# Two transformer layers: causal attention, int8 linear, gated feed-forward and layer norms

A Trainium2 kernel in raw Bass, and a series of changes to it. Each change is traced through the code, then its result is given.

The kernel runs two layers over two batches of 1024 tokens: causal attention with 16 heads and a residual layer norm in each, followed by an int8-quantised linear in the first and a gated feed-forward in the second. The tensor engine fills two PSUM banks in `ring` item by item and raises `filled`; the scalar engine drains items marked "A" and raises `hi_done`, and the vector engine drains items marked "D" and raises `lo_done`. Inside the head loops the tensor engine also writes scores into `s_ps`, `negate` moves them into `probs` with the row maximum, the scalar engine applies the exponential, and the transposed probabilities are multiplied by `v_stage` into `o_ps`. The sync engine loads inputs and stages per-head operands by DMA, and gpsimd builds the identity and the mask. Order between engines comes from explicit semaphore waits; the counts for `ring` items are recounted through `take` in each engine that uses them.

## The inputs

The reference program's inputs, by name, type and shape:

~~~text
L0_attn_x: float32 [2, 1024, 128]
L0_attn_wq: float32 [1024, 128]
L0_attn_wk: float32 [1024, 128]
L0_attn_wv: float32 [1024, 128]
L0_attn_wo: float32 [128, 1024]
L0_ffn_weight_q: int8 [128, 128]
L0_ffn_weight_scale: float32 [128]
L0_ffn_bias: float32 [128]
L1_attn_Wqkv_w: float32 [3072, 128]
L1_attn_Wqkv_b: float32 [3072]
L1_attn_Wo_w: float32 [128, 1024]
L1_attn_Wo_b: float32 [128]
L1_attn_ghost: float32 [16]
L1_ffn_w1_w: float32 [512, 128]
L1_ffn_w1_s: float32 [512]
L1_ffn_w2_w: float32 [512, 128]
L1_ffn_w2_s: float32 [512]
L1_ffn_h1_w: float32 [512, 512]
L1_ffn_h1_s: float32 [512]
L1_ffn_h2_w: float32 [512, 512]
L1_ffn_h2_s: float32 [512]
L1_ffn_w3_w: float32 [128, 512]
L1_ffn_w3_s: float32 [128]
~~~

## The kernel

This version passes the check below.

~~~python
from contextlib import ExitStack
import concourse.bass as bass
from concourse import mybir
F32 = mybir.dt.float32
F32R = mybir.dt.float32r
F16 = mybir.dt.float16
BF16 = mybir.dt.bfloat16
I32 = mybir.dt.int32
ALU = mybir.AluOpType
ACT = mybir.ActivationFunctionType
AX = mybir.AxisListType
P = 128
B, S = 2, 1024
H, D = 16, 64
T = B * S // P
TB = S // P
E = H * D
HID = 512
NC = HID // P
VW = 2 * D + 2
BANK = 512
SCALE = D ** -0.5
MASKED = -1.0e30
LN_EPS = 1e-5
Q_EPS = 1e-6
ROUND = 12582912.0
V_TOP = 16384.0
STEP_ITEMS = []
for _i in range(TB):
    _items = [("p", _i, j, min(j + 4, _i + 1)) for j in range(0, _i + 1, 4)]
    if _i in (2, 3):
        _items.append(("y", _i - 2, 0, 0))
    STEP_ITEMS.append(_items)
HEAD_ITEMS = sum(len(x) for x in STEP_ITEMS)
assert HEAD_ITEMS % 2 == 0
Y_LAST = [it[:2] for x in STEP_ITEMS for it in x].index(("y", 1))
STEPS = H * TB
def layers_kernel(nc, a, out):
    with ExitStack() as ctx:
        def sb(name, shape, dt=F32):
            return ctx.enter_context(nc.sbuf_tensor(name, shape, dt))
        def sem(name):
            return ctx.enter_context(nc.semaphore(name))
        ident = sb("ident", [P, P])
        ident_bf = sb("ident_bf", [P, P], BF16)
        mask = sb("mask", [P, S])
        x_tok = sb("x_tok", [P, T, P])
        z_tok = sb("z_tok", [P, T, P])
        xT_hi = sb("xT_hi", [P, T * P], F32R)
        xT_lo = sb("xT_lo", [P, T * P], F32R)
        a_all = sb("a_all", [P, H, 2, P], F32R)
        a_stage = sb("a_stage", [P, 2, 2, P], F32R)
        wvT_hi = sb("wvT_hi", [P, E], F32R)
        wvT_lo = sb("wvT_lo", [P, E], F32R)
        woT = sb("woT", [P, TB, P])
        v_flat = sb("v_all", [P, H * TB * VW], F16)
        v_all = v_flat[:, :].rearrange("p (h t w) -> p h t w", h=H, t=TB)
        v_stage_flat = sb("v_stage", [P, 2 * TB * VW], F16)
        v_stage = v_stage_flat[:, :].rearrange("p (a t w) -> p a t w", a=2, t=TB)
        v_tmp = sb("v_tmp", [P, 2, BANK])
        y_hi = sb("y_hi", [P, 2, S], F32R)
        y_lo = sb("y_lo", [P, 2, S], F32R)
        probs = sb("probs", [P, 2, S])
        pT_hi = sb("pT_hi", [P, 2, BANK], F16)
        pT_lo = sb("pT_lo", [P, 2, BANK], F16)
        o_all = sb("o_all", [P, TB, E])
        w_nat = sb("w_nat", [P, 4, TB, P])
        bv_bc = sb("bv_bc", [P, E])
        bo_bc = sb("bo_bc", [P, P])
        bq_nat = sb("bq_nat", [P, TB])
        y_bias = sb("y_bias", [P, H])
        y_bias_stage = sb("y_bias_stage", [P, 2])
        ghost_bc = sb("ghost_bc", [P, H])
        neg_max = sb("neg_max", [P, 2])
        tops = sb("tops", [P, 3])
        tops_all = sb("tops_all", [P, 3])
        v_bound = sb("v_bound", [P, 2])
        v_scale = sb("v_scale", [P, 2])
        l_ghost = sb("l_ghost", [P, 4])
        l_inv = sb("l_inv", [P, 4])
        bn = sb("bn", [P, T, 6])
        mv = sb("mv", [P, T, 2])
        var_e = sb("var_e", [P, T])
        std = sb("std", [P, T])
        rstd = sb("rstd", [P, T])
        newt = sb("newt", [P, T])
        q_amax = sb("q_amax", [P, T])
        q_scale = sb("q_scale", [P, T])
        q_inv = sb("q_inv", [P, T])
        wq8 = sb("wq8", [P, P], I32)
        wq_bf = sb("wq_bf", [P, P], BF16)
        wqT_bf = sb("wqT_bf", [P, P], BF16)
        ws_bc = sb("ws_bc", [P, P])
        fb_bc = sb("fb_bc", [P, P])
        s3_bc = sb("s3_bc", [P, P])
        s_col = sb("s_col", [P, 4, NC])
        xq_bf = v_stage_flat[:, 0:T * P].bitcast(BF16)
        xqT = sb("xqT", [P, T * P], BF16)
        flat_o = o_all[:, :, :].rearrange("p t e -> p (t e)")
        flat_v = v_flat[:, :].bitcast(F32)
        SIZES = [("w1", NC, 1), ("w2", NC, 1), ("h1", NC, NC), ("h2", NC, NC), ("w3", 1, NC)]
        nat, wT, at = {}, {}, 0
        for name, rows, cols in SIZES:
            n = rows * cols * P
            nat[name] = flat_o[:, at:at + n].rearrange("p (r f) -> p r f", r=rows)
            wT[name] = flat_v[:, at:at + n].rearrange("p (c o) -> p c o", c=cols)
            at += n
        h_a = flat_o[:, at:at + NC * BANK].rearrange("p (c n) -> p c n", c=NC)
        h_b = probs[:, :, :].rearrange("p a n -> p (a n)").rearrange("p (c n) -> p c n", c=NC)
        oT = probs[:, :, :].rearrange("p a (c n) -> p a c n", c=TB)
        gate = v_tmp
        ring = [ctx.enter_context(nc.psum_tensor(f"ring{i}", [P, BANK], F32)) for i in range(2)]
        s_ps = [ctx.enter_context(nc.psum_tensor(f"scores{i}", [P, 2, BANK], F32)) for i in range(2)]
        o_ps = [ctx.enter_context(nc.psum_tensor(f"o_ps{i}", [P, BANK], F32)) for i in range(2)]
        x_in = sem("x_in")
        att_w = [sem(f"att_w{i}") for i in range(2)]
        small_w = sem("small_w")
        column_w = sem("column_w")
        ffn_w = sem("ffn_w")
        consts = sem("consts")
        pool_chain = sem("pool_chain")
        filled = sem("filled")
        hi_done = sem("hi_done")
        lo_done = sem("lo_done")
        pre_done = sem("pre_done")
        scores_done = sem("scores_done")
        neg_done = sem("neg_done")
        exp_done = sem("exp_done")
        o_done = sem("o_done")
        o_free = sem("o_free")
        a_staged = [sem(f"a_staged{i}") for i in range(2)]
        v_staged = [sem(f"v_staged{i}") for i in range(2)]
        chain = sem("chain")
        tops_ready = sem("tops_ready")
        tops_reduced = sem("tops_reduced")
        var_ready = sem("var_ready")
        std_ready = sem("std_ready")
        x_ready = sem("x_ready")
        xq_ready = sem("xq_ready")
        scale_ready = sem("scale_ready")
        stored = sem("stored")
        block = ctx.enter_context(nc.Block())
        class Count:
            def __init__(self):
                self.item = self.hi = self.lo = 0
                self.ends = []
        def take(c, who):
            n = c.item
            c.item += 1
            if "A" in who:
                c.hi += 1
            if "D" in who:
                c.lo += 1
            c.ends.append((lo_done, c.lo) if "D" in who else (hi_done, c.hi))
            return n
        def bank_free(eng, c, n):
            if n >= 2:
                eng.wait_ge(*c.ends[n - 2])
        def skip_loop(c):
            n = H * HEAD_ITEMS
            for _ in range(n):
                take(c, "AD")
        def attention_items(layer):
            for j in range(4):
                yield "a", j, "AD"
            if layer:
                for j in range(2):
                    yield "yb", j, "D"
            for j in range(2):
                yield "wv", j, "AD"
            for j in range(2):
                yield "wo", j, "D"
            for j in range(4):
                yield "xT", j, "AD"
        def batch_items(b):
            for t in range(TB):
                for half in range(2):
                    yield "v", (b, t, half), "AD"
        def out_items(b):
            yield "oT", (b, 0, 0), "A"
            yield "oT", (b, 0, 1), "D"
            for t in range(TB):
                if t + 1 < TB:
                    yield "oT", (b, t + 1, 0), "A"
                    yield "oT", (b, t + 1, 1), "D"
                yield "proj", (b, t), "D"
        def quant_items():
            yield "wq", 0, "D"
            for j in range(4):
                yield "xq", j, "A"
            for j in range(4):
                yield "ql", j, "D"
        def ffn_items():
            for name, rows, cols in SIZES:
                for c in range(cols):
                    yield "fw", (name, rows, c), "A"
            for j in range(4):
                yield "fxT", j, "A"
            for n in range(4):
                for c in range(NC):
                    yield "g", (n, c), "A"
                    yield "u", (n, c), "D"
                for c in range(NC):
                    yield "m1", (n, c), "A"
                for c in range(NC):
                    yield "m2", (n, c), "A"
                yield "m3", (n, 0), "D"
        def a_heads(j):
            return [j % 2 + 2 * (4 * (j // 2) + k) for k in range(4)]
        fxT = w_nat[:, 0:2, :, :].rearrange("p a t e -> p (a t e)")
        @block.sync
        def _(sp):
            def load(dst, src, s, scattered=False):
                sp.dma_start(dst, src, allow_slow_non_contiguous=scattered).then_inc(s, 16)
            def raw(x):
                return x.bitcast(F32)
            def weights(layer):
                if layer == 0:
                    ws = [a["L0_attn_wq"], a["L0_attn_wk"], a["L0_attn_wv"]]
                    wo = a["L0_attn_wo"]
                else:
                    ws = [a["L1_attn_Wqkv_w"][E * i:E * (i + 1), :] for i in range(3)]
                    wo = a["L1_attn_Wo_w"]
                for i, w in enumerate(ws):
                    load(w_nat[:, i, :, :], w.rearrange("(c p) e -> p c e", p=P), att_w[layer])
                load(w_nat[:, 3, :, :], wo.rearrange("h (c e) -> h c e", c=TB), att_w[layer])
            def row(v):
                return v.rearrange("(o n) -> o n", o=1)
            load(x_tok[:, :, :], a["L0_attn_x"].rearrange("b (t p) e -> p (b t) e", p=P), x_in)
            weights(0)
            load(wq8[:, :], a["L0_ffn_weight_q"], small_w)
            load(ws_bc[:, :], row(a["L0_ffn_weight_scale"]).to_broadcast([P, P]), small_w)
            load(fb_bc[:, :], row(a["L0_ffn_bias"]).to_broadcast([P, P]), small_w)
            bias = a["L1_attn_Wqkv_b"]
            load(bv_bc[:, :], row(bias[2 * E:3 * E]).to_broadcast([P, E]), small_w)
            load(bo_bc[:, :], row(a["L1_attn_Wo_b"]).to_broadcast([P, P]), small_w)
            load(ghost_bc[:, :], row(a["L1_attn_ghost"]).to_broadcast([P, H]), small_w)
            load(s3_bc[:, :], row(a["L1_ffn_w3_s"]).to_broadcast([P, P]), small_w)
            load(bq_nat[:, :], bias[0:E].rearrange("(c p) -> p c", p=P), column_w, scattered=True)
            for i, name in enumerate(("w1_s", "w2_s", "h1_s", "h2_s")):
                load(s_col[:, i, :], a[f"L1_ffn_{name}"].rearrange("(c p) -> p c", p=P), column_w, scattered=True)
            c = Count()
            sp.wait_ge(consts, 4)
            sp.wait_ge(o_free, 2)
            for layer in range(2):
                for kind, _, who in attention_items(layer):
                    take(c, who)
                    if kind == "wo":
                        weights_used = c.item
                if layer == 0:
                    sp.wait_ge(filled, weights_used)
                    sp.wait_ge(tops_ready, 1)
                    weights(1)
                for b in range(B):
                    f = layer * B + b
                    sp.wait_ge(hi_done, c.hi)
                    sp.wait_ge(lo_done, c.lo)
                    for g in range(2):
                        load(raw(a_stage[:, g, :, :]), raw(a_all[:, g, :, :]), a_staged[g])
                        load(y_bias_stage[:, g:g + 1], y_bias[:, g:g + 1], a_staged[g])
                    for _, _, who in batch_items(b):
                        take(c, who)
                    sp.wait_ge(hi_done, c.hi)
                    sp.wait_ge(lo_done, c.lo)
                    for g in range(2):
                        load(v_stage[:, g, :, :], v_all[:, g, :, :], v_staged[g])
                    with sp.Fori(0, H // 2 - 1) as k:
                        for u in range(2):
                            sp.wait_ge(o_done, k * 4 + (2 * H * f + 2 * u + 1))
                            load(raw(a_stage[:, u, :, :]), raw(a_all[:, bass.ds(k * 2 + (u + 2), 1), :, :]
                                                               .rearrange("p o a e -> p (o a) e")), a_staged[u])
                            load(y_bias_stage[:, u:u + 1], y_bias[:, bass.ds(k * 2 + (u + 2), 1)], a_staged[u])
                            sp.wait_ge(o_done, k * 4 + (2 * H * f + 2 * u + 2))
                            load(v_stage[:, u, :, :], v_all[:, bass.ds(k * 2 + (u + 2), 1), :, :]
                                 .rearrange("p o t w -> p (o t) w"), v_staged[u])
                    sp.wait_ge(o_done, 2 * H * f + 2 * (H - 2) + 1)
                    load(raw(a_stage[:, 0, :, :]), raw(a_all[:, 0, :, :]), a_staged[0])
                    load(y_bias_stage[:, 0:1], y_bias[:, 0:1], a_staged[0])
                    for _ in range(2):
                        take(c, "AD")
                    skip_loop(c)
                    for _, _, who in out_items(b):
                        take(c, who)
                if layer == 0:
                    for _, _, who in quant_items():
                        take(c, who)
            sp.wait_ge(hi_done, c.hi)
            sp.wait_ge(lo_done, c.lo)
            for name, rows, cols in SIZES:
                w = a[f"L1_ffn_{name}_w"]
                load(nat[name], w.rearrange("(r p) f -> p r f", p=P), ffn_w)
            sp.wait_ge(x_ready, 4)
            load(out.rearrange("b (t p) e -> p (b t) e", p=P), x_tok[:, :, :], stored)
            sp.wait_ge(stored, 16)
        @block.gpsimd
        def _(pool):
            nc.gpsimd.memset(ident[:, :], 0.0).then_inc(pool_chain, 1)
            nc.gpsimd.memset(mask[:, :], 0.0).then_inc(pool_chain, 1)
            nc.gpsimd.memset(v_all[:, :, :, D:D + 2], 1.0).then_inc(consts, 1)
            pool.wait_ge(pool_chain, 2)
            nc.gpsimd.affine_select(out=ident[:, :], in_=ident[:, :], compare_op=ALU.not_equal, fill=1.0,
                                    base=0, pattern=[[-1, P]], channel_multiplier=1).then_inc(consts, 1)
            tri = mask[:, S - P:S]
            nc.gpsimd.affine_select(out=tri, in_=tri, compare_op=ALU.is_ge, fill=MASKED,
                                    base=0, pattern=[[-1, P]], channel_multiplier=1).then_inc(consts, 1)
            pool.wait_ge(consts, 3)
            nc.gpsimd.tensor_copy(ident_bf[:, :], ident[:, :]).then_inc(consts, 1)
            for layer in range(2):
                pool.wait_ge(tops_ready, layer + 1)
                nc.gpsimd.partition_all_reduce(tops_all[:, :], tops[:, :], P,
                                               bass.bass_isa.ReduceOp.max).then_inc(tops_reduced, 1)
        @block.tensor
        def _(pe):
            c = Count()
            mm = nc.tensor.matmul
            pe.wait_ge(consts, 4)
            def three(dst, w_hi, w_lo, m_hi, m_lo):
                mm(dst, w_hi, m_lo, start=True, stop=False)
                mm(dst, w_lo, m_hi, start=False, stop=False)
                return mm(dst, w_hi, m_hi, start=False, stop=True)
            def item(kind, w, who):
                n = take(c, who)
                bank_free(pe, c, n)
                ps = ring[n % 2]
                if kind == "a":
                    for k, h in enumerate(a_heads(w)):
                        r = slice(D * (h % 2), D * (h % 2) + D)
                        last = mm(ps[:, P * k:P * k + P], w_nat[r, 0, h // 2, :], w_nat[r, 1, h // 2, :],
                                  start=True, stop=True)
                elif kind == "yb":
                    r = slice(D * w, D * w + D)
                    for k in range(TB):
                        last = mm(ps[:, k:k + 1], w_nat[r, 1, k, :], bq_nat[r, k:k + 1], start=True, stop=True)
                elif kind in ("wv", "wo"):
                    for k in range(4):
                        last = nc.tensor.transpose(ps[:, P * k:P * k + P],
                                                   w_nat[:, 2 if kind == "wv" else 3, 4 * w + k, :], ident[:, :])
                elif kind in ("xT", "fxT"):
                    for k in range(4):
                        last = nc.tensor.transpose(ps[:, P * k:P * k + P], x_tok[:, 4 * w + k, :], ident[:, :])
                elif kind == "v":
                    b, t, half = w
                    tok = slice((b * TB + t) * P, (b * TB + t + 1) * P)
                    hf = slice(half * BANK, (half + 1) * BANK)
                    last = three(ps[:, :], xT_hi[:, tok], xT_lo[:, tok], wvT_hi[:, hf], wvT_lo[:, hf])
                elif kind == "oT":
                    b, t, half = w
                    for k in range(4):
                        last = nc.tensor.transpose(ps[:, P * k:P * k + P],
                                                   o_all[:, t, (4 * half + k) * P:(4 * half + k + 1) * P], ident[:, :])
                elif kind == "proj":
                    b, t = w
                    for k in range(TB):
                        last = mm(ps[:, 0:P], oT[:, t % 2, k, :], woT[:, k, :], start=(k == 0), stop=(k == TB - 1))
                elif kind == "wq":
                    last = nc.tensor.transpose(ps[:, 0:P // 2].bitcast(BF16), wq_bf[:, :], ident_bf[:, :])
                elif kind == "xq":
                    for k in range(4):
                        last = nc.tensor.transpose(ps[:, 64 * k:64 * k + 64].bitcast(BF16),
                                                   xq_bf[:, (4 * w + k) * P:(4 * w + k + 1) * P], ident_bf[:, :])
                elif kind == "ql":
                    for k in range(4):
                        t = 4 * w + k
                        last = mm(ps[:, P * k:P * k + P], xqT[:, t * P:(t + 1) * P], wqT_bf[:, :], start=True, stop=True)
                elif kind == "fw":
                    name, rows, col = w
                    for r in range(rows):
                        last = nc.tensor.transpose(ps[:, P * r:P * r + P], nat[name][:, r, col * P:(col + 1) * P],
                                                   ident[:, :])
                elif kind in ("g", "u"):
                    n_tok, cc = w
                    last = mm(ps[:, :], wT["w1" if kind == "g" else "w2"][:, 0, cc * P:(cc + 1) * P],
                              fxT[:, n_tok * BANK:(n_tok + 1) * BANK], start=True, stop=True)
                elif kind in ("m1", "m2"):
                    src = h_a if kind == "m1" else h_b
                    for k in range(NC):
                        last = mm(ps[:, :], wT["h1" if kind == "m1" else "h2"][:, k, w[1] * P:(w[1] + 1) * P],
                                  src[:, k, :], start=(k == 0), stop=(k == NC - 1))
                elif kind == "m3":
                    for t in range(4):
                        for k in range(NC):
                            last = mm(ps[:, t * P:(t + 1) * P], h_a[:, k, t * P:(t + 1) * P], wT["w3"][:, k, :],
                                      start=(k == 0), stop=(k == NC - 1))
                last.then_inc(filled, 1)
                return n
            def scores(i, slot, p):
                width = P * (i + 1)
                for lo in range(0, width, BANK):
                    n = max(min(BANK, width - lo), 2 * P)
                    last = three(s_ps[slot][:, lo // BANK, 0:n], y_hi[:, p, i * P:(i + 1) * P],
                                 y_lo[:, p, i * P:(i + 1) * P], keys_hi[:, lo:lo + n], keys_lo[:, lo:lo + n])
                last.then_inc(scores_done, 1)
            def y_part(ps, j, p):
                return three(ps, a_stage[:, p, 0, :], a_stage[:, p, 1, :], keys_hi[:, j * BANK:(j + 1) * BANK],
                             keys_lo[:, j * BANK:(j + 1) * BANK])
            def values(it, m, slot, k, u, f, base_lo):
                _, i, j0, j1 = it
                dst = o_ps[i // 4]
                c0 = (i % 4) * (D + 1)
                pe.wait_ge(lo_done, k * (2 * HEAD_ITEMS) + (base_lo + m + 1))
                if i % 4 == 0 and j0 == 0:
                    pe.wait_ge(o_free, k * 4 + (2 * H * f + 2 * u + i // 4 + 1))
                for j in range(j0, j1):
                    ph = pT_hi[:, slot, (j - j0) * P:(j - j0 + 1) * P]
                    pl = pT_lo[:, slot, (j - j0) * P:(j - j0 + 1) * P]
                    v = v_stage[:, u, j, :]
                    mm(dst[:, c0:c0 + D + 1], ph, v[:, 0:D + 1], start=(j == 0), stop=False)
                    mm(dst[:, c0:c0 + D], ph, v[:, D + 2:VW], start=False, stop=False)
                    last = mm(dst[:, c0:c0 + D + 1], pl, v[:, 0:D + 1], start=False, stop=(j == i))
                if i % 4 == 3 and j1 == i + 1:
                    last.then_inc(o_done, 1)
            for layer in range(2):
                pe.wait_ge(att_w[layer], 64)
                if layer == 0:
                    pe.wait_ge(x_in, 16)
                for kind, w, who in attention_items(layer):
                    if kind == "yb" and w == 0:
                        pe.wait_ge(column_w, 16 * 5)
                    if kind == "xT" and w == 0 and layer:
                        pe.wait_ge(x_ready, 2)
                    item(kind, w, who)
                pe.wait_ge(hi_done, c.hi)
                pe.wait_ge(lo_done, c.lo)
                for b in range(B):
                    f = layer * B + b
                    keys_hi = xT_hi[:, b * S:(b + 1) * S]
                    keys_lo = xT_lo[:, b * S:(b + 1) * S]
                    for kind, w, who in batch_items(b):
                        item(kind, w, who)
                    pe.wait_ge(a_staged[0], 32 * (9 * f + 1))
                    for j in range(2):
                        n = take(c, "AD")
                        bank_free(pe, c, n)
                        last = y_part(ring[n % 2][:, :], j, 0)
                        last.then_inc(filled, 1)
                    pe.wait_ge(lo_done, c.lo)
                    if f:
                        pe.wait_ge(neg_done, (STEPS + 1) * f)
                    scores(0, 0, 0)
                    scores(1, 1, 0)
                    base_lo, base_item = c.lo, c.item
                    with pe.Fori(0, H // 2) as k:
                        for u in range(2):
                            m = u * HEAD_ITEMS
                            pending = None
                            pe.wait_ge(v_staged[u], k * 16 + 16 * (8 * f + 1))
                            for i in range(TB):
                                pe.wait_ge(exp_done, k * 16 + ((STEPS + 1) * f + u * 8 + i + 1))
                                for it in STEP_ITEMS[i]:
                                    slot = (base_item + m) % 2
                                    ps = ring[slot]
                                    pe.wait_ge(lo_done, k * (2 * HEAD_ITEMS) + (base_lo + m - 1))
                                    if it[0] == "y":
                                        if it[1] == 0:
                                            pe.wait_ge(a_staged[1 - u], k * 32 + 32 * ((8 * f + 1) if u == 0 else (9 * f + 2)))
                                        last = y_part(ps[:, :], it[1], 1 - u)
                                        last.then_inc(filled, 1)
                                    else:
                                        for j in range(it[2], it[3]):
                                            last = nc.tensor.transpose(ps[:, (j - it[2]) * P:(j - it[2] + 1) * P],
                                                                       probs[:, i % 2, j * P:(j + 1) * P], ident[:, :])
                                        last.then_inc(filled, 1)
                                    if pending is not None:
                                        values(*pending, k, u, f, base_lo)
                                        pending = None
                                    if it[0] == "p":
                                        pending = (it, m, slot)
                                    m += 1
                                nxt = (i + 2) % TB
                                if i + 2 == TB:
                                    pe.wait_ge(lo_done, k * (2 * HEAD_ITEMS) + (base_lo + u * HEAD_ITEMS + Y_LAST + 1))
                                pe.wait_ge(neg_done, k * 16 + ((STEPS + 1) * f + u * 8 + i + 1))
                                scores(nxt, i % 2, u if i + 2 < TB else 1 - u)
                            values(*pending, k, u, f, base_lo)
                    skip_loop(c)
                    for kind, w, who in out_items(b):
                        if kind == "oT" and w[1] == 0 and w[2] == 0:
                            pe.wait_ge(o_free, 2 + 2 * H * (f + 1))
                        if kind == "proj":
                            pe.wait_ge(hi_done, c.hi - (1 if w[1] + 1 < TB else 0))
                            pe.wait_ge(lo_done, c.lo - (1 if w[1] + 1 < TB else 0))
                        item(kind, w, who)
                if layer == 0:
                    pe.wait_ge(xq_ready, 2)
                    for kind, w, who in quant_items():
                        if kind == "ql" and w == 0:
                            pe.wait_ge(hi_done, c.hi)
                            pe.wait_ge(lo_done, c.lo)
                        item(kind, w, who)
            pe.wait_ge(ffn_w, 16 * len(SIZES))
            for kind, w, who in ffn_items():
                if kind == "fxT" and w == 0:
                    pe.wait_ge(x_ready, 3)
                if kind in ("g", "m1", "m2", "m3") and w[1] == 0:
                    pe.wait_ge(hi_done, c.hi)
                    pe.wait_ge(lo_done, c.lo)
                item(kind, w, who)
        @block.scalar
        def _(act):
            c = Count()
            copy = ACT.Copy
            def item(kind, w, who, layer=0):
                n = take(c, who)
                if "A" not in who:
                    return
                act.wait_ge(filled, n + 1)
                ps = ring[n % 2]
                func, scale, src = copy, 1.0, ps[:, :]
                if kind == "a":
                    h0 = a_heads(w)[0]
                    dst = a_all[:, h0:h0 + 7:2, 0, :]
                    src = ps[:, :].rearrange("p (k e) -> p k e", k=4)
                elif kind == "wv":
                    dst = wvT_hi[:, w * BANK:(w + 1) * BANK]
                elif kind == "xT":
                    dst = xT_hi[:, w * BANK:(w + 1) * BANK]
                elif kind == "v":
                    b, t, half = w
                    if t == 0 and half == 0:
                        act.wait_ge(scale_ready, layer + 1)
                    if layer:
                        act.wait_ge(pre_done, b * 2 * TB + 2 * t + half + 1)
                        src = v_tmp[:, n % 2, :]
                    dst = v_all[:, 8 * half:8 * half + 8, t, 0:D]
                    src = src.rearrange("p (h d) -> p h d", h=8)
                    scale = v_scale[:, 0:1]
                elif kind == "oT":
                    b, t, half = w
                    dst = oT[:, t % 2, 4 * half:4 * half + 4, :].rearrange("p k n -> p (k n)")
                elif kind == "xq":
                    dst = xqT[:, w * BANK:(w + 1) * BANK]
                    src = ps[:, 0:BANK // 2].bitcast(BF16)
                elif kind == "fw":
                    name, rows, col = w
                    dst = wT[name][:, col, :]
                    src = ps[:, 0:rows * P]
                elif kind == "fxT":
                    dst = fxT[:, w * BANK:(w + 1) * BANK]
                elif kind == "g":
                    act.wait_ge(lo_done, c.lo - 1)
                    func, scale, dst = ACT.Silu, s_col[:, 0, w[1]:w[1] + 1], gate[:, w[1] % 2, :]
                elif kind == "m1":
                    func, scale, dst = ACT.Gelu, s_col[:, 2, w[1]:w[1] + 1], h_b[:, w[1], :]
                elif kind == "m2":
                    func, scale, dst = ACT.Gelu, s_col[:, 3, w[1]:w[1] + 1], h_a[:, w[1], :]
                nc.scalar.activation(dst, src, func, scale=scale).then_inc(hi_done, 1)
            def y_hi_part(ps, j, p, bias):
                dst = y_hi[:, p, j * BANK:(j + 1) * BANK]
                if bias is None:
                    nc.scalar.activation(dst, ps, copy).then_inc(hi_done, 1)
                else:
                    nc.scalar.activation(dst, ps, ACT.Identity, bias=bias).then_inc(hi_done, 1)
            def exps(i):
                x = probs[:, i % 2, 0:P * (i + 1)]
                nc.scalar.activation(x, x, ACT.Exp, bias=neg_max[:, i % 2:i % 2 + 1], scale=-1.0).then_inc(exp_done, 1)
            def std_of(n):
                act.wait_ge(var_ready, n)
                nc.scalar.activation(std[:, :], var_e[:, :], ACT.Sqrt).then_inc(std_ready, 1)
            for layer in range(2):
                for kind, w, who in attention_items(layer):
                    item(kind, w, who)
                for b in range(B):
                    f = layer * B + b
                    for kind, w, who in batch_items(b):
                        item(kind, w, who, layer)
                    for j in range(2):
                        n = take(c, "AD")
                        act.wait_ge(filled, n + 1)
                        y_hi_part(ring[n % 2][:, :], j, 0, y_bias_stage[:, 0:1] if layer else None)
                    act.wait_ge(neg_done, (STEPS + 1) * f + 1)
                    exps(0)
                    base_item = c.item
                    with act.Fori(0, H // 2) as k:
                        for u in range(2):
                            m = u * HEAD_ITEMS
                            for i in range(TB):
                                for q, it in enumerate(STEP_ITEMS[i]):
                                    slot = (base_item + m) % 2
                                    act.wait_ge(filled, k * (2 * HEAD_ITEMS) + (base_item + m + 1))
                                    if it[0] == "y":
                                        bias = y_bias_stage[:, 1 - u:2 - u] if layer else None
                                        y_hi_part(ring[slot][:, :], it[1], 1 - u, bias)
                                    else:
                                        n = (it[3] - it[2]) * P
                                        nc.scalar.activation(pT_hi[:, slot, 0:n], ring[slot][:, 0:n], copy).then_inc(hi_done, 1)
                                    m += 1
                                    if q == 0:
                                        act.wait_ge(neg_done, k * 16 + ((STEPS + 1) * f + u * TB + i + 2))
                                        exps((i + 1) % TB)
                    skip_loop(c)
                    for kind, w, who in out_items(b):
                        item(kind, w, who)
                std_of(2 * layer + 1)
                if layer == 0:
                    for kind, w, who in quant_items():
                        item(kind, w, who)
                    std_of(2)
            act.wait_ge(column_w, 16 * 5)
            for kind, w, who in ffn_items():
                item(kind, w, who)
            std_of(4)
        @block.vector
        def _(dve):
            c = Count()
            steps = [0]
            tt, ts, stt = nc.vector.tensor_tensor, nc.vector.tensor_scalar, nc.vector.scalar_tensor_tensor
            def link(ins):
                steps[0] += 1
                ins.then_inc(chain, 1)
                dve.wait_ge(chain, steps[0])
            def item(kind, w, who, layer=0):
                n = take(c, who)
                if "D" not in who:
                    return
                ps = ring[n % 2]
                dve.wait_ge(filled, n + 1)
                if kind == "v" and layer:
                    b, t, half = w
                    tt(v_tmp[:, n % 2, :], ps[:, :], bv_bc[:, half * BANK:(half + 1) * BANK], ALU.add).then_inc(pre_done, 1)
                if "A" in who or kind == "u":
                    dve.wait_ge(hi_done, c.hi)
                if kind == "a":
                    h0 = a_heads(w)[0]
                    tt(a_all[:, h0:h0 + 7:2, 1, :], ps[:, :].rearrange("p (k e) -> p k e", k=4),
                       a_all[:, h0:h0 + 7:2, 0, :].bitcast(F32), ALU.subtract).then_inc(lo_done, 1)
                elif kind in ("wv", "xT"):
                    hi, lo = (wvT_hi, wvT_lo) if kind == "wv" else (xT_hi, xT_lo)
                    r = slice(w * BANK, (w + 1) * BANK)
                    tt(lo[:, r], ps[:, :], hi[:, r].bitcast(F32), ALU.subtract).then_inc(lo_done, 1)
                elif kind == "yb":
                    nc.vector.tensor_copy(y_bias[:, w:w + 2 * TB - 1:2], ps[:, 0:TB]).then_inc(lo_done, 1)
                elif kind == "wo":
                    nc.vector.tensor_copy(woT[:, 4 * w:4 * w + 4, :].rearrange("p k n -> p (k n)"), ps[:, :]).then_inc(lo_done, 1)
                elif kind == "v":
                    b, t, half = w
                    src = v_tmp[:, n % 2, :] if layer else ps[:, :]
                    v = v_all[:, 8 * half:8 * half + 8, t, :]
                    stt(out=v[:, :, D + 2:VW], in0=src.rearrange("p (h d) -> p h d", h=8), scalar=v_scale[:, 0:1],
                        in1=v[:, :, 0:D], op0=ALU.mult, op1=ALU.subtract).then_inc(lo_done, 1)
                elif kind == "oT":
                    b, t, half = w
                    nc.vector.tensor_copy(oT[:, t % 2, 4 * half:4 * half + 4, :].rearrange("p k n -> p (k n)"),
                                          ps[:, :]).then_inc(lo_done, 1)
                elif kind == "proj":
                    b, t = w
                    stt(out=z_tok[:, b * TB + t, :], in0=ps[:, 0:P], scalar=v_scale[:, 1:2],
                        in1=x_tok[:, b * TB + t, :], op0=ALU.mult, op1=ALU.add).then_inc(lo_done, 1)
                elif kind == "wq":
                    nc.vector.tensor_copy(wqT_bf[:, :], ps[:, 0:P // 2].bitcast(BF16)).then_inc(lo_done, 1)
                elif kind == "ql":
                    for k in range(4):
                        t = 4 * w + k
                        last = stt(out=z_tok[:, t, :], in0=ps[:, k * P:(k + 1) * P], scalar=q_scale[:, t:t + 1],
                                   in1=ws_bc[:, :], op0=ALU.mult, op1=ALU.mult)
                    last.then_inc(lo_done, 1)
                elif kind == "u":
                    stt(out=h_a[:, w[1], :], in0=ps[:, :], scalar=s_col[:, 1, w[1]:w[1] + 1],
                        in1=gate[:, w[1] % 2, :], op0=ALU.mult, op1=ALU.mult).then_inc(lo_done, 1)
                elif kind == "m3":
                    tt(z_tok[:, 4 * w[0]:4 * w[0] + 4, :], ps[:, :].rearrange("p (t f) -> p t f", t=4),
                       s3_bc[:, :].unsqueeze(1).to_broadcast([P, 4, P]), ALU.mult).then_inc(lo_done, 1)
            def y_lo_part(ps, j, p, bias):
                r = slice(j * BANK, (j + 1) * BANK)
                if bias is None:
                    tt(y_lo[:, p, r], ps, y_hi[:, p, r].bitcast(F32), ALU.subtract).then_inc(lo_done, 1)
                else:
                    stt(out=y_lo[:, p, r], in0=ps, scalar=bias, in1=y_hi[:, p, r].bitcast(F32),
                        op0=ALU.add, op1=ALU.subtract).then_inc(lo_done, 1)
            def negate(i):
                w = P * (i + 1)
                nc.vector.tensor_tensor_reduce(
                    out=probs[:, i % 2, 0:w], in0=s_ps[i % 2][:, :, :].rearrange("p a n -> p (a n)")[:, 0:w],
                    in1=mask[:, S - w:S], scale=-SCALE, scalar=-MASKED, op0=ALU.add, op1=ALU.min,
                    accum_out=neg_max[:, i % 2:i % 2 + 1]).then_inc(neg_done, 1)
            def normalise(half, head, head_col, k, at, layer):
                ps = o_ps[half][:, 0:4 * (D + 1)].rearrange("p (t d) -> p t d", t=4)
                rows = ps[:, :, D:D + 1]
                per = 2 if layer else 1
                if layer:
                    tt(l_ghost[:, :].unsqueeze(2), rows, ghost_bc[:, head].unsqueeze(1).to_broadcast([P, 4, 1]),
                       ALU.add).then_inc(chain, 1)
                    dve.wait_ge(chain, k * (4 * per) + (at + 1))
                    rows = l_ghost[:, :].unsqueeze(2)
                nc.vector.reciprocal(l_inv[:, :].unsqueeze(2), rows).then_inc(chain, 1)
                dve.wait_ge(chain, k * (4 * per) + (at + per))
                tt(o_all[:, 4 * half:4 * half + 4, bass.ds(head_col, D)],
                   ps[:, :, 0:D], l_inv[:, :].unsqueeze(2).to_broadcast([P, 4, D]), ALU.mult).then_inc(o_free, 1)
            def layernorm(n):
                for t in range(T):
                    last = nc.vector.bn_stats(bn[:, t, :], z_tok[:, t, :])
                link(last)
                for t in range(T):
                    last = nc.vector.bn_aggr(mv[:, t, :], bn[:, t, :])
                link(last)
                var = mv[:, :, 1]
                nc.vector.tensor_scalar(var_e[:, :], var, LN_EPS, None, ALU.add).then_inc(var_ready, 1)
                dve.wait_ge(std_ready, n)
                link(nc.vector.reciprocal(rstd[:, :], std[:, :]))
                link(tt(newt[:, :], rstd[:, :], rstd[:, :], ALU.mult))
                link(tt(newt[:, :], newt[:, :], var_e[:, :], ALU.mult))
                link(ts(newt[:, :], newt[:, :], -0.5, 1.5, ALU.mult, ALU.add))
                link(tt(rstd[:, :], rstd[:, :], newt[:, :], ALU.mult))
                for t in range(T):
                    last = ts(x_tok[:, t, :], z_tok[:, t, :], mv[:, t, 0:1], rstd[:, t:t + 1], ALU.subtract, ALU.mult)
                last.then_inc(x_ready, 1)
                dve.wait_ge(x_ready, n)
            def bounds(layer):
                nc.vector.tensor_reduce(tops[:, 0:1], x_tok[:, :, :].rearrange("p t e -> p (t e)"), AX.X, ALU.max,
                                        apply_absolute_value=True)
                nc.vector.tensor_reduce(tops[:, 1:2], w_nat[:, 2, :, :].rearrange("p c e -> p (c e)"), AX.X, ALU.max,
                                        apply_absolute_value=True)
                nc.vector.tensor_reduce(tops[:, 2:3], bv_bc[:, :], AX.X, ALU.max,
                                        apply_absolute_value=True).then_inc(tops_ready, 1)
            def scale_of_v(layer):
                dve.wait_ge(tops_reduced, layer + 1)
                link(tt(v_bound[:, 0:1], tops_all[:, 0:1], tops_all[:, 1:2], ALU.mult))
                link(stt(out=v_bound[:, 1:2], in0=v_bound[:, 0:1], scalar=float(P), in1=tops_all[:, 2:3],
                         op0=ALU.mult, op1=ALU.add))
                link(ts(v_scale[:, 1:2], v_bound[:, 1:2], 1e-30, 1.0 / V_TOP, ALU.max, ALU.mult))
                nc.vector.reciprocal(v_scale[:, 0:1], v_scale[:, 1:2]).then_inc(scale_ready, 1)
                dve.wait_ge(scale_ready, layer + 1)
            def all_tiles(x):
                return x[:, :].unsqueeze(1).to_broadcast([P, T, P])
            dve.wait_ge(x_in, 16)
            dve.wait_ge(small_w, 16 * 7)
            dve.wait_ge(consts, 4)
            nc.vector.tensor_copy(wq_bf[:, :], wq8[:, :]).then_inc(xq_ready, 1)
            nc.vector.memset(l_ghost[:, :], 0.0).then_inc(o_free, 1)
            nc.vector.memset(y_bias[:, :], 0.0).then_inc(o_free, 1)
            for layer in range(2):
                per = 2 if layer else 1
                dve.wait_ge(att_w[layer], 64)
                bounds(layer)
                for kind, w, who in attention_items(layer):
                    item(kind, w, who)
                scale_of_v(layer)
                for b in range(B):
                    f = layer * B + b
                    for kind, w, who in batch_items(b):
                        item(kind, w, who, layer)
                    for j in range(2):
                        n = take(c, "AD")
                        dve.wait_ge(hi_done, c.hi)
                        y_lo_part(ring[n % 2][:, :], j, 0, y_bias_stage[:, 0:1] if layer else None)
                    dve.wait_ge(scores_done, (STEPS + 2) * f + 1)
                    if f:
                        dve.wait_ge(exp_done, (STEPS + 1) * f)
                    negate(0)
                    base_item, base_hi, base_chain = c.item, c.hi, steps[0]
                    with dve.Fori(0, H // 2) as k:
                        for u in range(2):
                            m = u * HEAD_ITEMS
                            head = bass.ds(k * 2 + u, 1)
                            head_col = k * (2 * D) + u * D
                            for i in range(TB):
                                dve.wait_ge(scores_done, k * 16 + ((STEPS + 2) * f + u * TB + i + 2))
                                dve.nop(nofuse=True)
                                negate((i + 1) % TB)
                                for q, it in enumerate(STEP_ITEMS[i]):
                                    slot = (base_item + m) % 2
                                    dve.wait_ge(hi_done, k * (2 * HEAD_ITEMS) + (base_hi + m + 1))
                                    if it[0] == "y":
                                        bias = y_bias_stage[:, 1 - u:2 - u] if layer else None
                                        y_lo_part(ring[slot][:, :], it[1], 1 - u, bias)
                                    else:
                                        n = (it[3] - it[2]) * P
                                        tt(pT_lo[:, slot, 0:n], ring[slot][:, 0:n], pT_hi[:, slot, 0:n],
                                           ALU.subtract).then_inc(lo_done, 1)
                                    m += 1
                                    if i == 4 and q == 0:
                                        dve.wait_ge(o_done, k * 4 + (2 * H * f + 2 * u + 1))
                                        normalise(0, head, head_col, k, base_chain + 2 * u * per, layer)
                            dve.wait_ge(o_done, k * 4 + (2 * H * f + 2 * u + 2))
                            normalise(1, head, head_col, k, base_chain + (2 * u + 1) * per, layer)
                    steps[0] += 2 * H * per
                    skip_loop(c)
                    dve.wait_ge(exp_done, (STEPS + 1) * (f + 1))
                    for kind, w, who in out_items(b):
                        item(kind, w, who)
                dve.wait_ge(lo_done, c.lo)
                z_all = z_tok[:, :, :]
                if layer:
                    link(tt(z_all, z_all, all_tiles(bo_bc), ALU.add))
                layernorm(2 * layer + 1)
                if layer == 0:
                    link(nc.vector.tensor_reduce(q_amax[:, :], x_tok[:, :, :], AX.X, ALU.max, apply_absolute_value=True))
                    link(ts(q_scale[:, :], q_amax[:, :], Q_EPS, 1.0 / 127.0, ALU.max, ALU.mult))
                    link(nc.vector.reciprocal(q_inv[:, :], q_scale[:, :]))
                    link(tt(z_all, x_tok[:, :, :], q_inv[:, :].unsqueeze(2).to_broadcast([P, T, P]), ALU.mult))
                    link(ts(z_all, z_all, -128.0, 127.0, ALU.max, ALU.min))
                    ts(xq_bf, z_all.rearrange("p t e -> p (t e)"), ROUND, ROUND, ALU.add, ALU.subtract).then_inc(xq_ready, 1)
                    for kind, w, who in quant_items():
                        item(kind, w, who)
                    dve.wait_ge(lo_done, c.lo)
                    link(tt(z_all, z_all, all_tiles(fb_bc), ALU.add))
                    link(tt(z_all, z_all, x_tok[:, :, :], ALU.add))
                    layernorm(2)
            dve.wait_ge(column_w, 16 * 5)
            for kind, w, who in ffn_items():
                item(kind, w, who)
            dve.wait_ge(lo_done, c.lo)
            link(tt(z_all, z_all, x_tok[:, :, :], ALU.add))
            layernorm(4)
INPUTS = ["L0_attn_x", "L0_attn_wq", "L0_attn_wk", "L0_attn_wv", "L0_attn_wo", "L0_ffn_weight_q",
          "L0_ffn_weight_scale", "L0_ffn_bias", "L1_attn_Wqkv_w", "L1_attn_Wqkv_b", "L1_attn_Wo_w",
          "L1_attn_Wo_b", "L1_attn_ghost", "L1_ffn_w1_w", "L1_ffn_w1_s", "L1_ffn_w2_w", "L1_ffn_w2_s",
          "L1_ffn_h1_w", "L1_ffn_h1_s", "L1_ffn_h2_w", "L1_ffn_h2_s", "L1_ffn_w3_w", "L1_ffn_w3_s"]
def kernel(**inputs):
    import numpy as np
    import concourse.bacc as bacc
    from concourse.bass_utils import run_bass_kernel_spmd
    nc = bacc.Bacc("TRN2", target_bir_lowering=False, num_devices=1)
    arrays, aps = {}, {}
    for name in INPUTS:
        x = np.ascontiguousarray(inputs[name])
        if x.dtype.kind in "iu":
            x = x.astype(np.int32)
        arrays[f"in_{name}"] = x
        aps[name] = nc.dram_tensor(f"in_{name}", x.shape, mybir.dt.from_np(x.dtype), kind="ExternalInput").ap()
    out = nc.dram_tensor("out_x", (B, S, P), F32, kind="ExternalOutput").ap()
    layers_kernel(nc, aps, out)
    r = run_bass_kernel_spmd(nc, [arrays], core_ids=[0])
    return r.results[0]["out_x"]
~~~

## The check

Each version is built for the chip and then run in the instruction-level simulator with its race detector on. The run must end, and the outputs must be finite and agree with the reference within bounds. A version can fail by a data race (a PSUM bank conflict among them), a semaphore race, a deadlock, NaN or inf, wrong values, a read of memory that it has not written, or a refusal by the build. The simulator fills memory that was never written with NaN and refuses most reads of bytes that still belong to an earlier tile.

## Change 1, to the kernel above

~~~diff
--- before.py
+++ after.py
@@ -5,7 +5,7 @@
 F32R = mybir.dt.float32r
 F16 = mybir.dt.float16
 BF16 = mybir.dt.bfloat16
-I32 = mybir.dt.int32
+I8 = mybir.dt.int8
 ALU = mybir.AluOpType
 ACT = mybir.ActivationFunctionType
 AX = mybir.AxisListType
@@ -87,7 +87,7 @@
         q_amax = sb("q_amax", [P, T])
         q_scale = sb("q_scale", [P, T])
         q_inv = sb("q_inv", [P, T])
-        wq8 = sb("wq8", [P, P], I32)
+        wq8 = sb("wq8", [P, P], I8)
         wq_bf = sb("wq_bf", [P, P], BF16)
         wqT_bf = sb("wqT_bf", [P, P], BF16)
         ws_bc = sb("ws_bc", [P, P])
@@ -617,7 +617,7 @@
                 if kind == "v" and layer:
                     b, t, half = w
                     tt(v_tmp[:, n % 2, :], ps[:, :], bv_bc[:, half * BANK:(half + 1) * BANK], ALU.add).then_inc(pre_done, 1)
-                if "A" in who or kind == "u":
+                if "A" in who:
                     dve.wait_ge(hi_done, c.hi)
                 if kind == "a":
                     h0 = a_heads(w)[0]
@@ -813,8 +813,6 @@
     arrays, aps = {}, {}
     for name in INPUTS:
         x = np.ascontiguousarray(inputs[name])
-        if x.dtype.kind in "iu":
-            x = x.astype(np.int32)
         arrays[f"in_{name}"] = x
         aps[name] = nc.dram_tensor(f"in_{name}", x.shape, mybir.dt.from_np(x.dtype), kind="ExternalInput").ap()
     out = nc.dram_tensor("out_x", (B, S, P), F32, kind="ExternalOutput").ap()
~~~

The change declares `wq8` as int8, drops the host cast of integer inputs to int32, and limits the vector `item`'s `hi_done` wait to items with "A" in `who`. Two things are to be checked: whether each "u" item reads its slot of `gate` only after the scalar engine's Silu has written it, and whether the DRAM tensor for `L0_ffn_weight_q` has the element type of `wq8`.

In `ffn_items` each "g" item is marked "A" and the "u" item after it "D". For "g" the scalar engine's Silu writes `gate[:, w[1] % 2, :]` and raises `hi_done`; for "u" the vector engine's `stt` reads that slot as `in1`. With the test cut to `if "A" in who:`, "u" waits on `filled` alone. The tensor engine raises that count after `bank_free`, which looks two items back. For the first "u" that is the last "fxT" item, which brings `hi_done` to 1042, while the Silu of the "g" in between raises it to 1043. The tensor engine goes from the "g" matmul to the "u" matmul without asking for 1043, so `filled` says nothing about the Silu. The `stt` can read slot 0 while the Silu is still writing it.

The weight arrives as int8, the width in the name `wq8`, and `mybir.dt.from_np(x.dtype)` now keeps that type, which `wq8` shares. The load is a plain copy and the build proceeds. In the run, the first "u" races with the Silu on `v_tmp`, the buffer that `gate` names.

Verdict: it fails with a data race.

Result: the version failed with a data race.

~~~text
RaceCondition: Single-core race (core 0)
READ(v_tmp) without proper synchronization with prior op WRITE(v_tmp) which is Activation instruction #1562, but this READ is only synchronized with Activation instructions through #1561.
Prior Instruction I-5448 : ACT Activation wait:S[lo_done]>=1062 out=[dt.float32@v_tmp_set:[[1024, 128], [1, 512]]] in=[dt.float32@ring1_set:[[512, 128], [1, 512]], 0, dt.float32@s_col_set:[[16, 128], [1, 1]], 0] func=ActivationFunctionType.Silu  update:S[hi_done]++1
[cut]
~~~

## Change 2, to the kernel above

~~~diff
--- before.py
+++ after.py
@@ -5,7 +5,7 @@
 F32R = mybir.dt.float32r
 F16 = mybir.dt.float16
 BF16 = mybir.dt.bfloat16
-I32 = mybir.dt.int32
+I8 = mybir.dt.int8
 ALU = mybir.AluOpType
 ACT = mybir.ActivationFunctionType
 AX = mybir.AxisListType
@@ -87,7 +87,7 @@
         q_amax = sb("q_amax", [P, T])
         q_scale = sb("q_scale", [P, T])
         q_inv = sb("q_inv", [P, T])
-        wq8 = sb("wq8", [P, P], I32)
+        wq8 = sb("wq8", [P, P], I8)
         wq_bf = sb("wq_bf", [P, P], BF16)
         wqT_bf = sb("wqT_bf", [P, P], BF16)
         ws_bc = sb("ws_bc", [P, P])
~~~

The change declares `wq8` as int8 in place of int32 and leaves the host code that prepares the inputs as it was. Two things are to be checked: whether the DMA that `load` issues into `wq8` has the same element type on both sides, and whether the `tensor_copy` into `wq_bf` reads every weight at its true value.

`kernel` still runs `x = x.astype(np.int32)` on every input whose kind is in "iu", and each DRAM tensor takes its type from `mybir.dt.from_np(x.dtype)`. `L0_ffn_weight_q` is therefore int32 in DRAM, 512 bytes per row of 128 elements, while `wq8` is now int8, 128 bytes per row. `load(wq8[:, :], a["L0_ffn_weight_q"], small_w)` issues `sp.dma_start`, a DMA of the sync engine. Its two sides differ in type, so it would have to cast. The Trainium skill's page "DMA: Bandwidth & Descriptors" ties a cast during DMA to GpSimd's software descriptors and says that this is enforced at build time. The sync engine cannot issue this transfer.

`nc.vector.tensor_copy(wq_bf[:, :], wq8[:, :])` waits for `small_w` at 112, the seven loads of 16, and then converts int8 to bf16. Integers from -128 to 127 fit the eight significant bits of bf16, so the conversion itself would keep every weight. It is never reached: the sync block is traced first, and the build refuses the load there.

Verdict: the build refuses it.

Result: the version was refused by the build.

~~~text
ValueError: only gpsimd can initiate dmas that cast (dtypes that differ, or float32r to float32r), but attempted to cast in_=AP(tensor=DRamTensorHandle(name='in_L0_ffn_weight_q', shape=VecI64([128, 128]), dtype=dt.int32, base_partition=0, manual_sbuf_range=None, manual_base_name=None, donated_from=None), offset=0, ap=[[128, 128], [1, 128]], const_val=None, runtime_checks=(), dep_tracking_offset=None) to out=AP(tensor=SBTensorHandle(name='wq8', shape=VecI64([128, 128]), dtype=dt.int8, base_partition=0, manual_sbuf_range=None, manual_base_name=None, donated_from=None), offset=0, ap=[[128, 128], [1, 128]], const_val=None, runtime_checks=(), dep_tracking_offset=None)
  line 821, in kernel: layers_kernel(nc, aps, out)
  line 211, in layers_kernel: @block.sync
  line 231, in _: load(wq8[:, :], a["L0_ffn_weight_q"], small_w)
[cut]
~~~

## Change 3, to the kernel above

~~~diff
--- before.py
+++ after.py
@@ -676,14 +676,15 @@
                 ps = o_ps[half][:, 0:4 * (D + 1)].rearrange("p (t d) -> p t d", t=4)
                 rows = ps[:, :, D:D + 1]
                 per = 2 if layer else 1
+                at = base_chain + (2 * u + half) * per
                 if layer:
-                    tt(l_ghost[:, :].unsqueeze(2), rows, ghost_bc[:, head].unsqueeze(1).to_broadcast([P, 4, 1]),
-                       ALU.add).then_inc(chain, 1)
+                    ghost = ghost_bc[:, bass.ds(k * 2 + u, 1)].unsqueeze(1).to_broadcast([P, 4, 1])
+                    tt(l_ghost[:, :].unsqueeze(2), rows, ghost, ALU.add).then_inc(chain, 1)
                     dve.wait_ge(chain, k * (4 * per) + (at + 1))
                     rows = l_ghost[:, :].unsqueeze(2)
                 nc.vector.reciprocal(l_inv[:, :].unsqueeze(2), rows).then_inc(chain, 1)
                 dve.wait_ge(chain, k * (4 * per) + (at + per))
-                tt(o_all[:, 4 * half:4 * half + 4, bass.ds(head_col, D)],
+                tt(o_all[:, 4 * half:4 * half + 4, bass.ds(k * (2 * D) + u * D, D)],
                    ps[:, :, 0:D], l_inv[:, :].unsqueeze(2).to_broadcast([P, 4, D]), ALU.mult).then_inc(o_free, 1)
             def layernorm(n):
                 for t in range(T):
~~~

The change makes `normalise` compute `at`, the `ghost_bc` column and the `o_all` column itself from `base_chain`, `u`, `k` and `half`, while its signature and calls stay. Two things are to be checked: whether `u` and `base_chain` inside `normalise` hold the calling step's values when each call is traced, and whether the recomputed `at` gives `chain` thresholds that match the increments made before them.

`normalise` is nested in the vector block's `_`, where `for u in range(2)` binds `u` and the line ahead of the head loop binds `base_chain`. It neither takes nor assigns these names, so each call reads the enclosing function's value at that moment. Both calls stand in the body of `for u`, which Python unrolls while the loop is traced: `u` is 0 for two calls and 1 for two, and `base_chain` is the current batch's. `k * 2 + u` and `k * (2 * D) + u * D` are the expressions behind `head` and `head_col`, with maxima 15 and 960, so both slices stay inside 16 and 1024 columns.

A call raises `chain` `per` times: the reciprocal in layer 0, the add and the reciprocal in layer 1. `2 * u + half` runs 0, 1, 2, 3, the calls already made in the trip. In layer 1 `at` is `base_chain` plus 0, 2, 4, 6, and the waits ask for one and two more; `k * (4 * per)` adds the 8 of each earlier trip. In layer 0 the offsets are 0 to 3, with 4 per trip. Every threshold equals the increments issued up to that wait.

Verdict: it passes the check.

Result: the version passed the check.

## Change 4, to the kernel above

~~~diff
--- before.py
+++ after.py
@@ -5,7 +5,7 @@
 F32R = mybir.dt.float32r
 F16 = mybir.dt.float16
 BF16 = mybir.dt.bfloat16
-I32 = mybir.dt.int32
+I8 = mybir.dt.int8
 ALU = mybir.AluOpType
 ACT = mybir.ActivationFunctionType
 AX = mybir.AxisListType
@@ -87,7 +87,7 @@
         q_amax = sb("q_amax", [P, T])
         q_scale = sb("q_scale", [P, T])
         q_inv = sb("q_inv", [P, T])
-        wq8 = sb("wq8", [P, P], I32)
+        wq8 = sb("wq8", [P, P], I8)
         wq_bf = sb("wq_bf", [P, P], BF16)
         wqT_bf = sb("wqT_bf", [P, P], BF16)
         ws_bc = sb("ws_bc", [P, P])
@@ -754,7 +754,7 @@
                             head_col = k * (2 * D) + u * D
                             for i in range(TB):
                                 dve.wait_ge(scores_done, k * 16 + ((STEPS + 2) * f + u * TB + i + 2))
-                                dve.nop(nofuse=True)
+                                dve.wait_ge(consts, 4)
                                 negate((i + 1) % TB)
                                 for q, it in enumerate(STEP_ITEMS[i]):
                                     slot = (base_item + m) % 2
@@ -813,8 +813,6 @@
     arrays, aps = {}, {}
     for name in INPUTS:
         x = np.ascontiguousarray(inputs[name])
-        if x.dtype.kind in "iu":
-            x = x.astype(np.int32)
         arrays[f"in_{name}"] = x
         aps[name] = nc.dram_tensor(f"in_{name}", x.shape, mybir.dt.from_np(x.dtype), kind="ExternalInput").ap()
     out = nc.dram_tensor("out_x", (B, S, P), F32, kind="ExternalOutput").ap()
~~~

The change declares `wq8` as int8, drops the host cast of integer inputs to int32, and puts `dve.wait_ge(consts, 4)` where `dve.nop(nofuse=True)` stood. Two things are to be checked: whether `negate` in the loop starts only after its step's `scores_done` count is reached, and whether the DRAM tensor for `L0_ffn_weight_q` has the element type of `wq8`.

In each step the vector engine meets the wait on `scores_done`, then the new wait, then `negate((i + 1) % TB)`. The tensor engine raises `scores_done` twice ahead of the loop and once at the end of each step. Step `i` of the first head asks for `i + 2`: step 0 needs the second count, which is tile 1, and step 7 needs the ninth, which is the next head's tile 0 issued in step 6. Each trip adds 16 and each batch 2 + 128 = 130, as the threshold does. That wait is unchanged and still stands ahead of `negate` in the engine's own stream; the `nop` carried no semaphore. `consts` gets four increments from gpsimd, nothing lowers it, and the vector block waited for 4 at its start, so the new wait always passes.

The weight arrives as int8, the width in the name `wq8`. Without the host cast, `mybir.dt.from_np(x.dtype)` gives int8 in DRAM, and `wq8` is int8 too, so the sync engine's load is a plain copy. The `tensor_copy` into `wq_bf` then converts values from -128 to 127, which bf16 holds exactly.

Verdict: it passes the check.

Result: the version passed the check.

## Change 5, to the kernel above

~~~diff
--- before.py
+++ after.py
@@ -754,7 +754,7 @@
                             head_col = k * (2 * D) + u * D
                             for i in range(TB):
                                 dve.wait_ge(scores_done, k * 16 + ((STEPS + 2) * f + u * TB + i + 2))
-                                dve.nop(nofuse=True)
+                                dve.nop()
                                 negate((i + 1) % TB)
                                 for q, it in enumerate(STEP_ITEMS[i]):
                                     slot = (base_item + m) % 2
@@ -813,8 +813,6 @@
     arrays, aps = {}, {}
     for name in INPUTS:
         x = np.ascontiguousarray(inputs[name])
-        if x.dtype.kind in "iu":
-            x = x.astype(np.int32)
         arrays[f"in_{name}"] = x
         aps[name] = nc.dram_tensor(f"in_{name}", x.shape, mybir.dt.from_np(x.dtype), kind="ExternalInput").ap()
     out = nc.dram_tensor("out_x", (B, S, P), F32, kind="ExternalOutput").ap()
~~~

The change drops `nofuse=True` from the `dve.nop` ahead of `negate` in the head loop and removes the host cast of integer inputs to int32. Two things are to be checked: whether `negate` in the loop starts only after its step's `scores_done` count is reached, and whether the DRAM tensor for `L0_ffn_weight_q` has the element type of `wq8`, declared with `I32`.

`dve.wait_ge(scores_done, k * 16 + ((STEPS + 2) * f + u * TB + i + 2))` remains in front of `negate((i + 1) % TB)`. The tensor engine gives two counts ahead of the loop and one per step, so step `i` of the first head waits for `i + 2`, the count that ends tile `(i + 1) % TB`. The `nop` line between them names no semaphore, with or without `nofuse=True`. This place holds.

`L0_ffn_weight_q` arrives as int8, the width in the name `wq8`. With the host cast gone, `mybir.dt.from_np(x.dtype)` makes its DRAM tensor int8, 128 bytes per row. `wq8` is still declared with `I32`, 512 bytes per row. `load(wq8[:, :], a["L0_ffn_weight_q"], small_w)` goes through `sp.dma_start`, so a DMA of the sync engine would have to widen each element. By the Trainium skill's page "DMA: Bandwidth & Descriptors", only GpSimd's software descriptors can cast, and the rule is enforced at build time. The sync block is the first one traced, so the build stops at this load and no instruction runs.

Verdict: the build refuses it.

Result: the version was refused by the build.

~~~text
ValueError: only gpsimd can initiate dmas that cast (dtypes that differ, or float32r to float32r), but attempted to cast in_=AP(tensor=DRamTensorHandle(name='in_L0_ffn_weight_q', shape=VecI64([128, 128]), dtype=dt.int8, base_partition=0, manual_sbuf_range=None, manual_base_name=None, donated_from=None), offset=0, ap=[[128, 128], [1, 128]], const_val=None, runtime_checks=(), dep_tracking_offset=None) to out=AP(tensor=SBTensorHandle(name='wq8', shape=VecI64([128, 128]), dtype=dt.int32, base_partition=0, manual_sbuf_range=None, manual_base_name=None, donated_from=None), offset=0, ap=[[128, 128], [1, 128]], const_val=None, runtime_checks=(), dep_tracking_offset=None)
  line 819, in kernel: layers_kernel(nc, aps, out)
  line 211, in layers_kernel: @block.sync
  line 231, in _: load(wq8[:, :], a["L0_ffn_weight_q"], small_w)
[cut]
~~~
